# A change to a kernel

A Trainium2 kernel in Tile. Each change is traced through the code before it is run; then its result is given, and at the end why.

## The inputs

From the reference program:

~~~python
kernel_name = 'mk_gnn_preln_d1_gnn_r8_42dbf4'
_drawn_inputs = setup_inputs
def setup_inputs(seed: int=0):
    np.random.seed(seed)
    _w = jnp.asarray
    def _rec_inputs():
        import jax
        import jax.numpy as jnp
        _gk = jax.random.key(seed)
        x = -0.0003713 + 1 * jax.random.normal(jax.random.fold_in(_gk, 1), (12500, 128), jnp.float32)
        src = jax.random.randint(jax.random.fold_in(_gk, 2), (200000,), 0, 12500, jnp.int32)
        dst = jax.random.randint(jax.random.fold_in(_gk, 3), (200000,), 0, 12500, jnp.int32)
        _o = jnp.argsort(dst, stable=True)
        src = src[_o]
        dst = dst[_o]
        edge_weight = jax.random.uniform(jax.random.fold_in(_gk, 12), (200000,), jnp.float32, 0.0, 0.999999)
        return (x, src, dst, edge_weight)
    x, src, dst, edge_weight = _rec_inputs()
    def _L0_gnn_setup():
        import jax
        import jax.numpy as jnp
        import numpy as np
        N = 12500
        D = 128
        M = 200000
        TOPK = 16
        DECAY_LAMBDA = 1.0
        key = jax.random.key(seed)
        ks = jax.random.split(key, 7)
        scale = 1.0 / np.sqrt(D)
        return {'node_feats': jax.random.normal(ks[0], (N, D), jnp.float32), 'edge_index': jax.random.randint(ks[1], (2, M), 0, N, dtype=jnp.int64), 'edge_dt': jax.random.uniform(ks[2], (M,), jnp.float32), 'W_self': jax.random.normal(ks[3], (D, D), jnp.float32) * scale, 'W_msg': jax.random.normal(ks[4], (D, D), jnp.float32) * scale, 'W_Q': jax.random.normal(ks[5], (D, D), jnp.float32) * scale, 'W_K': jax.random.normal(ks[6], (D, D), jnp.float32) * scale}
    _L0_gnn_all = _L0_gnn_setup()
    _L0_gnn_in = {k: v for k, v in _L0_gnn_all.items() if k in ('W_self', 'W_msg', 'W_Q', 'W_K')}
    del _L0_gnn_all
    return {'x': x, 'src': src, 'dst': dst, 'edge_weight': edge_weight, 'L0_gnn_W_self': _L0_gnn_in['W_self'], 'L0_gnn_W_msg': _L0_gnn_in['W_msg'], 'L0_gnn_W_Q': _L0_gnn_in['W_Q'], 'L0_gnn_W_K': _L0_gnn_in['W_K']}
def setup_inputs(seed=0):
    import zlib
    import numpy as np
    out = dict(_drawn_inputs(seed))
    spreads = {}
    factors = {}
    for name, (base, spread) in spreads.items():
        noise = np.random.default_rng([zlib.crc32(name.encode()), seed]).standard_normal(out[name].shape)
        drawn = base * np.exp(spread * noise) if base else spread * noise
        out[name] = jnp.asarray(drawn.astype(out[name].dtype))
    for name, factor in factors.items():
        out[name] = (out[name] * factor).astype(out[name].dtype)
    return out
~~~

## The kernel

This version passes the check below. Parts that the changes do not touch are left out, as marked.

~~~python
import math
from contextlib import ExitStack
import concourse.bass as bass
import concourse.tile as tile
from concourse import mybir
from concourse.bass import ds
from concourse.masks import make_identity
from concourse._compat import with_exitstack
F32 = mybir.dt.float32
BF16 = mybir.dt.bfloat16
I32 = mybir.dt.int32
U32 = mybir.dt.uint32
U8 = mybir.dt.uint8
AF = mybir.ActivationFunctionType
OP = mybir.AluOpType
AX = mybir.AxisListType
SP = mybir.EngineType.SP
ACT = mybir.EngineType.Activation
PSUM = bass.MemoryType.PSUM
P = 128
TOPK = 16
EPS = 1e-5
NEG = -(2.0 ** 120)
FLOOR = -(2.0 ** 119)
GC = 12
NQ = 4
QC = GC // NQ
QN = P // NQ
SQ = 32
HALO = 64
QE = QC * P
HW = QE + HALO
WB = -(-HW // P)
CPR = 14
GPR = 2
MID = QN // 2 - 1
BIG = 2.0 ** 110
CUT = -(2.0 ** 75)
LOW = -(2.0 ** 126)
LEAST, MOST = 2.0 ** -30, 4.0
RAW = 6
XRUN = 5
HB = 9
QB = 4
LATE = 11
FIRST_OFF, FIRST_COLS = 15, 11
ACT_COLS = (0, 0, 0, 0, 0)
DVE_COLS = (0, 0, 0, 0, 0, 0, 0)
TABLE_AT = 105440
SG = 2
AHEAD = 6
BN = 512
BT = BN // P
REACH = 64
MQ = REACH + QN // 2
MA = 2 * REACH + QN
def largest_divisor(n, most):
    return max(d for d in range(1, most + 1) if n % d == 0)
def bc(ap, n):
    return ap.unsqueeze(2).to_broadcast([ap.shape[0], ap.shape[1], n])
def upper(ap):
    return ap.bitcast(BF16).rearrange("p (n two) -> p n two", two=2)[:, :, 1]
# ... lines 63 to 75 left out
):
    nc = tc.nc
    N, D = x.shape
    (M,) = src.shape
    assert D == P and N >= BN and M < 1 << 24
    NT = -(-N // P)
    LAST = N - (NT - 1) * P
    CH = -(-M // P)
    G = -(-CH // GC)
    U = NQ * G
    NL = N * QE // M
    assert NL * M == N * QE
    NB = -(-N // BN)
    assert (CH - GC * (G - 1)) % QC == 0
    UV = -(-M // QE)
    RW = CPR * P
    RR = -(-CH // CPR)
    RF = M // RW
    REM = M - RF * RW
    assert RR <= P and RF > 1 and (REM == 0 or REM >= P)
    CW = max(GC * (G + 1), RR * CPR)
    DW = GPR * GC * P
    DR = -(-G // GPR)
    DL = HALO + DW + P
    DF = M // DW
    DK = DF if M > DF * DW else DF - 1
    NW = GPR * NQ
    assert DR <= P and DK > 1 and DK * DW + P <= M and DK == DR - 1
    RG, FG = 4, 2
    assert DR * GPR % RG == 0
    const = ctx.enter_context(tc.tile_pool(name="const", bufs=1))
    dram = ctx.enter_context(tc.tile_pool(name="dram", bufs=1, space=bass.MemoryType.DRAM))
    psum = ctx.enter_context(tc.tile_pool(name="psum", bufs=1, space=PSUM))
    h_tab = dram.tile([N, D], F32, name="h_tab")
    m_rows = dram.tile([DR * GPR, NQ * 2 * HW], BF16, name="m_rows")
    h_edges = dram.tile([M, D], F32, name="h_edges")
    d_tab = dram.tile([RR * RW], F32, name="d_tab")
    a_tab = dram.tile([RR * RW], I32, name="a_tab")
    def bank(tag, bufs):
        return psum.tile([P, 512], F32, tag=tag, bufs=bufs, name=tag)
    ident = const.tile([P, P], F32, name="ident")
    ones = const.tile([P, 1], F32, name="ones")
    nvec = const.tile([P, 1], F32, name="nvec")
    nmod = const.tile([P, 1], F32, name="nmod")
    apart = const.tile([2 * NQ + 1, P], BF16, name="apart")
    rels = [const.tile([2 * NQ + 1, RG * HW], BF16, name=f"rels{i}") for i in range(2)]
    qh = [const.tile([P, NQ * QN], F32, name=f"qh{i}") for i in range(QB)]
    wt = [const.tile([P, WB * P], F32, name=f"wt{i}") for i in range(2)]
    wT = [const.tile([P, WB * P], F32, name=f"wT{i}") for i in range(2)]
    acc = [psum.tile([P, 2, P], F32, name=f"acc{k}") for k in range(2)]
    a_qk = const.tile([P, P], F32, name="a_qk")
    wselfT = const.tile([P, P], F32, name="wselfT")
    wmsgT = const.tile([P, P], F32, name="wmsgT")
    idx_all = const.tile([P, CW], I32, name="idx_all")
    row_i = const.tile([1, U], I32, name="row_i")
    any_i = const.tile([1, 1], I32, name="any_i")
    uns = const.tile([1, 1], F32, name="uns")
    rows_pool = ctx.enter_context(tc.tile_pool(name="rows", bufs=1))
    own = [min(GC, CH - GC * g) for g in range(G)]
    per_pass = sum(ACT_COLS) + sum(DVE_COLS)
    off = [0] * G
    for n, g in enumerate(range(FIRST_OFF, G - LATE)):
        off[g] = (n + 1) * per_pass // P - n * per_pass // P
        assert own[g] == GC and off[g] < QC
    in_turn = [(g, k) for g in range(G) for k in range(P * off[g])]
    begins = {g: FIRST_COLS + n // per_pass for n, (g, k) in enumerate(in_turn) if k == 0}
    for n, (g, k) in enumerate(in_turn):
        assert FIRST_COLS + n // per_pass <= g - 3
    T = [{} for _ in range(G)]
    def gather(g, j0, j1, index, table=h_tab):
        if j0 == 0:
            T[g]["hs"] = rows_pool.tile([P, GC, D], F32, name="hs", bufs=HB)
        for j in range(j0, j1):
            d = nc.gpsimd.indirect_dma_start(
                out=T[g]["hs"][:, j, :], out_offset=None, in_=table[0:N, :],
                in_offset=bass.IndirectOffsetOnAxis(ap=index(j), axis=0))
        return d
    AT_ONCE = 32
    SYNC = mybir.DependencyInfo(mybir.DependencyClass.Sync, mybir.DependencyReason.DATA)
    pe = {}
    def gathers_begun(gs, table, after=None):
        for g in gs:
            d = gather(g, 0, 1, lambda j: idx_all[:, GC * g + j:GC * g + j + 1], table)
            if after is not None:
                tc.add_manual_dep(d.ins, after.ins.name, SYNC, reason="behind a step of x's norms")
            gather(g, 1, own[g], lambda j: idx_all[:, GC * g + j:GC * g + j + 1], table)
    def mm(*args, **how):
        pe["last"] = nc.tensor.matmul(*args, **how)
    def turn(*args):
        pe["last"] = nc.tensor.transpose(*args)
    def gather_next(g):
        gather(g, 0, own[g] - off[g], lambda j: idx_all[:, GC * g + j:GC * g + j + 1])
    def row_stats(pool, rows, n, name, between=lambda: None):
        st = pool.tile([rows.shape[0], n, 6], F32, bufs=1, name=f"st{name}")
# ... lines 170 to 174 left out
        sm = pool.tile([rows.shape[0], n], F32, bufs=1, name=f"sm{name}")
        dm = pool.tile([rows.shape[0], n], F32, bufs=1, name=f"dm{name}")
        rs = pool.tile([rows.shape[0], n], F32, bufs=1, name=f"rs{name}")
# ... lines 178 to 186 left out
    def normed(rows, n0, n1, rs, sm):
        if n0 == 0:
            nc.vector.reciprocal(rs, rs)
            nc.vector.scalar_tensor_tensor(sm, sm, -0.5, rs, op0=OP.mult, op1=OP.mult)
        for t in range(n0, n1):
            norms.append(nc.scalar.activation(rows[:, t, :], rows[:, t, :], AF.Relu, bias=sm[:, t:t + 1],
                                              scale=rs[:, t:t + 1]))
    def raw_stats(g):
        T[g]["raw"] = row_stats(rows_pool, T[g]["hs"], own[g], f"r{g % 2}")
    def raw_normed(g):
        normed(T[g]["hs"], 0, own[g], *T[g]["raw"])
    B = [{} for _ in range(NB)]
    tiles_of = lambda b: -(-(min(N, BN * (b + 1)) - BN * b) // P)
    def block_loaded(into, table, b):
        n = min(N, BN * (b + 1)) - BN * b
        full = n // P
        if full:
            nc.sync.dma_start(into[:, 0:full, :],
                              table[BN * b:BN * b + P * full, :].rearrange("(t p) d -> p t d", p=P))
        if n > P * full:
            nc.sync.dma_start(into[0:n - P * full, full, :], table[BN * b + P * full:BN * b + n, :])
    def load_h(b, table=h_tab):
        B[b]["hb"] = hb = rows_pool.tile([P, BT, D], F32, name="hb", bufs=2)
        if BN * (b + 1) > N:
            nc.vector.memset(hb, 0.0)
        block_loaded(hb, table, b)
    later = []
    order = ctx.enter_context(ExitStack())
    order.enter_context(tc.manual_schedule())
    HP = largest_divisor(N, P)
    HT = N // HP
    sizes, left = [], HT
    for n in (5, 10, 20, 25, 25, 15):
        sizes.append(min(n, left))
        left -= sizes[-1]
    sizes = [n for n in sizes + [left] if n]
    cuts = [(a, b) for a, b in ((0, HP - HP % 16), (HP - HP % 16, HP)) if a < b]
    by_part = lambda a: a[0:N, :].rearrange("(p t) d -> p t d", t=HT)
    with tc.tile_pool(name="edges", bufs=1) as ep, ExitStack() as stage:
        prep = stage.enter_context(tc.tile_pool(name="prep", bufs=1))
        src_r = ep.tile([RR, RW], I32, name="src_r")
        dst_r = ep.tile([DR, DL], I32, name="dst_r")
        ew_r = ep.tile([RR, RW], F32, name="ew_r")
        m_r = ep.tile([DR, NW, 2, HW], BF16, name="m_r")
        b_i = ep.tile([1, U], I32, name="b_i")
        bad = ep.tile([P, 4], F32, name="bad")
        row = ep.tile([1, 2, U + 1], F32, name="row")
        line = ep.tile([1, UV], F32, name="line")
        ws = [ep.tile([P, P], F32, name=f"w{k}_sb") for k in range(4)]
        def sixteens(a, b):
            m = b - (b - a) % 16
            return [(p, q) for p, q in ((a, m), (m, b)) if p < q]
        def load_rows(t, a):
            for p0, p1 in sixteens(0, RF):
                nc.sync.dma_start(t[p0:p1, 0:RW], a[p0 * RW:p1 * RW].rearrange("(p c) -> p c", c=RW))
            if REM:
                nc.sync.dma_start(t[RF:RF + 1, 0:REM], a[RF * RW:M].rearrange("(p c) -> p c", p=1))
                nc.sync.dma_start(t[RF:RF + 1, REM:RW], a[0:RW - REM].rearrange("(p c) -> p c", p=1))
        def to_columns(rows, lo, put):
            for j0 in range(0, CPR, 4):
                j1 = min(j0 + 4, CPR)
                pt = bank("t", 2)
                for j in range(j0, j1):
                    nc.tensor.transpose(pt[:, (j - j0) * RR:(j - j0 + 1) * RR],
                                        rows[:, lo + j * P:lo + (j + 1) * P], ident[0:RR, 0:RR])
                put(lambda t: t[:, j0:j1, :],
                    pt[:, 0:(j1 - j0) * RR].rearrange("e (j p) -> e j p", p=RR))
        first_i = ep.tile([P, AHEAD], I32, name="first_i")
# ... lines 255 to 262 left out
        nc.gpsimd.iota(line, pattern=[[NL, UV]], base=0, channel_multiplier=0,
                       allow_small_or_imprecise_dtypes=True)
        def load_dst():
            nc.sync.dma_start(dst_r[0:1, HALO:DL], dst[0:DW + P].rearrange("(p c) -> p c", p=1))
            for p0, p1 in sixteens(1, DK):
                nc.sync.dma_start(dst_r[p0:p1, :],
                                  bass.AP(dst.tensor, dst.offset + p0 * DW - HALO, [[DW, p1 - p0], [1, DL]]))
            nc.sync.dma_start(dst_r[DK:DK + 1, 0:HALO + M - DK * DW],
                              dst[DK * DW - HALO:M].rearrange("(p c) -> p c", p=1))
        xs, t = [], 0
        for i, n in enumerate(sizes):
            xg = prep.tile([HP, n, D], F32, name=f"xg{i}")
# ... lines 275 to 301 left out
        def finish(i):
            t0, n, xg = xs[i]
            normed(xg, 0, n, *stat[i])
            for a, b in cuts:
                nc.sync.dma_start(by_part(h_tab)[a:b, t0:t0 + n, :], xg[a:b])
            for node, g in pace.items():
                if t0 <= node < t0 + n:
                    gathers_begun((g,), x, norms[node])
        pace = {5: 1, 35: 2, 68: 3, 92: 4}
        first, count = row[:, 0, 0:U], row[:, 1, 0:U]
        side = ep.tile([P, NQ + 1], F32, name="side")
        lane = ep.tile([P, NQ], F32, name="lane")
        form = ep.tile([P, 2 * NQ + 1], F32, name="form")
        dst_f = dst_r.bitcast(F32)
        near = m_r[:, :, 0, :]
        def lanes_made():
# ... lines 318 to 327 left out
            mid = ep.tile([P, 1], F32, name="mid")
# ... lines 329 to 333 left out
        def firsts_made():
            nc.vector.tensor_scalar(row[:, 0, 1:UV], b_i[:, 1:UV], 1.0, None, op0=OP.add)
            nc.vector.tensor_sub(count, row[:, 0, 1:U + 1], first)
            nc.vector.tensor_copy(row_i, first)
            nc.vector.tensor_sub(line, row[:, 0, 0:UV], line)
        def nears_begun():
            gathers_begun((5,), x, nc.scalar.copy(dst_f, dst_r))
            for w in range(NW):
                c = HALO + QE * w
                nc.vector.tensor_scalar(near[:, w, :], dst_f[:, c:c + HW], dst_f[:, c - 1:c], float(MID + 1),
                                        op0=OP.subtract, op1=OP.subtract)
        def nears_made():
            nc.vector.tensor_scalar(near, near, -float(MID + 1), float(MID + 1), op0=OP.max, op1=OP.min)
        ahead = {1: lanes_made, 2: firsts_made}
        def between(i):
            if i in ahead:
                ahead[i]()
            finish(i)
        for i in range(len(xs)):
            if i + 1 < len(xs):
                stat[i + 1] = row_stats(prep, xs[i + 1][2], sizes[i + 1], f"x{i + 1}", lambda: between(i))
            else:
                raw_stats(0)
                finish(i)
        block0 = row_stats(rows_pool, B[0]["hb"], BT, "b0")
        raw_stats(1)
        nears_begun()
# ... lines 361 to 372 left out
        nc.scalar.copy(apart, pb[0:2 * NQ + 1, 0:P])
        normed(B[0]["hb"], 0, BT, *block0)
        raw_normed(1)
        fade = nc.scalar.activation(ew_r[:, 0:RW], ew_r[:, 0:RW], AF.Exp, scale=-1.0)
# ... lines 377 to 384 left out
        FP = 512
        fell = ep.tile([DR, DW // FP], F32, name="fell")
        drops = ep.tile([DR, DW], BF16, name="drops")
# ... lines 388 to 393 left out
        spill = ep.tile([DR, NW], F32, name="spill")
        ends_at = lambda c: dst_f[:, c:c + DW - QE + 1:QE]
        c = HALO + QE
        nc.vector.tensor_tensor(spill, ends_at(c - 1), ends_at(c + HALO), op=OP.is_equal)
        nc.vector.tensor_reduce(bad[0:DR, 2:3], spill, axis=AX.X, op=OP.add)
        nc.vector.tensor_reduce(bad[0:DR, 1:2], fell, axis=AX.X, op=OP.add)
        ends = ep.tile([RR, 2], F32, name="ends")
        nc.vector.tensor_reduce(ends[:, 0:1], ew_r[:, 0:RW], axis=AX.X, op=OP.min)
        nc.vector.tensor_reduce(ends[:, 1:2], ew_r[:, 0:RW], axis=AX.X, op=OP.max)
        nc.vector.tensor_scalar(ends[:, 0:1], ends[:, 0:1], LEAST, None, op0=OP.is_lt)
        nc.vector.tensor_scalar(ends[:, 1:2], ends[:, 1:2], MOST, None, op0=OP.is_gt)
        nc.vector.tensor_add(bad[0:RR, 0:1], ends[:, 0:1], ends[:, 1:2])
        flags = ep.tile([1, 4], F32, name="flags")
        nc.vector.tensor_reduce(flags[:, 0:1], count, axis=AX.X, op=OP.max)
        nc.vector.tensor_scalar(flags[:, 0:1], flags[:, 0:1], float(QN - 1), None, op0=OP.is_gt)
        nc.vector.tensor_tensor(line, line, line, op=OP.mult)
# ... lines 410 to 412 left out
        badc = rows_pool.tile([P, 4], F32, name="badc")
        nc.vector.tensor_copy(badc, bad)
    def all_checked():
        pb = bank("t", 2)
        nc.tensor.matmul(pb[0:1, 0:4], lhsT=ones, rhs=badc, start=True, stop=True)
        total = rows_pool.tile([1, 1], F32, name="total")
        nc.vector.tensor_reduce(total, pb[0:1, 0:4], axis=AX.X, op=OP.add)
        nc.vector.tensor_scalar(any_i, total, 1.0, None, op0=OP.min)
        nc.vector.tensor_scalar(uns, pb[0:1, 1:2], 1.0, None, op0=OP.min)
    later += [all_checked]
    def to_out(pool, po, hT_cols, agg, rden, x_t):
        agn = pool.tile([P, D], F32, name="agn")
        nc.scalar.activation(agn, agg, AF.Copy, scale=rden)
        nc.tensor.transpose(po[:, 0:P], agn, ident)
        aggT = pool.tile([P, P], F32, name="aggT")
        nc.scalar.copy(aggT, po[:, 0:P])
        nc.tensor.matmul(po[:, P:2 * P], lhsT=hT_cols, rhs=wselfT, start=True, stop=False)
        nc.tensor.matmul(po[:, P:2 * P], lhsT=aggT, rhs=wmsgT, start=False, stop=True)
        o = pool.tile([P, D], F32, name="o")
        nc.vector.scalar_tensor_tensor(o, po[:, P:2 * P], 0.0, x_t, op0=OP.max, op1=OP.add)
        return o
    def softmax_rest(pool, v16):
        top = pool.tile([P, 1], F32, name="top")
        nc.vector.tensor_scalar(top, v16[:, 0:1], FLOOR, None, op0=OP.max)
        nm = pool.tile([P, 1], F32, name="nm")
        nc.vector.tensor_scalar(nm, top, -1.0, None, op0=OP.mult)
        e16 = pool.tile([P, TOPK], F32, name="e16")
        den = pool.tile([P, 1], F32, name="den")
        nc.scalar.activation(e16, v16, AF.Exp, bias=nm, accum_out=den)
        rden = pool.tile([P, 1], F32, name="rden")
        nc.vector.tensor_scalar(rden, den, 0.25, None, op0=OP.max)
        nc.vector.reciprocal(rden, rden)
        return top, e16, rden
    with tc.tile_pool(name="win", bufs=2) as win:
        starts = {}
        table = win.tile([P, NB * BN], F32, name="table", bufs=1)
        def behind(d, product):
            if product is not None:
                tc.add_manual_dep(d.ins, product.ins.name, SYNC, reason="behind the last of some products")
        def starts_known(g):
            n = min(SG, G - g)
            valid = min(NQ * n, UV - NQ * g)
            _, found = nc.values_load_multi_w_load_instructions(
                row_i[0:1, NQ * g:NQ * g + valid], engines=[ACT], min_val=0, max_val=N,
                skip_runtime_bounds_check_because="nodes' numbers")
            for k, st in enumerate(found):
                starts[NQ * g + k] = st
        def at_window(u, base, cols):
            st = nc.s_assert_within(starts[u] - base, 0, cols - QN, skip_runtime_bounds_check_because="told by line")
            return ds(st, QN)
        windows = lambda g: own[g] // QC
        def h_turned(b):
            B[b]["ph"] = po = bank("o", 2)
            for t in range(tiles_of(b)):
                turn(po[:, t * P:(t + 1) * P], B[b]["hb"][:, t, :], ident)
        def h_out(b, by=None):
            n = tiles_of(b) * P
            B[b]["hT"] = table[:, BN * b:BN * b + BN]
            (by or nc.scalar.copy)(B[b]["hT"][:, 0:n], B[b]["ph"][:, 0:n])
        def q_made(b):
            n = tiles_of(b) * P
            B[b]["pq"] = po = bank("o", 2)
            mm(po[:, 0:n], lhsT=a_qk, rhs=B[b]["hT"][:, 0:n], start=True, stop=True)
        def q_window(b):
            if "q" not in B[b]:
                B[b]["q"] = win.tile([P, MQ + BN + MQ], F32, name="qw", bufs=4)
            return B[b]["q"]
        def q_out(b):
            n = tiles_of(b) * P
            po = B[b]["pq"]
            nc.scalar.copy(q_window(b)[:, MQ:MQ + n], po[:, 0:n])
            if b:
                nc.scalar.copy(q_window(b - 1)[:, MQ + BN:], po[:, 0:MQ])
            if b + 1 < NB:
                nc.scalar.copy(q_window(b + 1)[:, 0:MQ], po[:, BN - MQ:BN])
        def placed(g):
            if g % SG == 0:
                starts_known(g)
            for h in range(windows(g)):
                u = NQ * g + h
                b = (NL * u + QN // 2) // BN
                d = nc.scalar.copy(qh[g % QB][:, QN * h:QN * (h + 1)],
                                   B[b]["q"][:, at_window(u, BN * b - MQ, MQ + BN + MQ)])
                if h == 0 and g >= QB:
                    behind(d, T[g - QB]["scored"])
            T[g]["placed"] = d
        def load_faded(g0):
            into = win.tile([P, FG, HW], F32, name="faded")
            n = min(FG, G - g0)
            for g in range(g0, g0 + n):
                T[g]["faded"] = into[:, g - g0, :]
            whole = [k for k in range(n) if windows(g0 + k) == NQ]
            for k in [k for k in range(n) if k not in whole]:
                g = g0 + k
                nc.sync.dma_start(into[0:QN * windows(g), k, :],
                                  bass.AP(d_tab.tensor, d_tab.offset + GC * P * g, [[QE, windows(g)], [0, QN], [1, HW]]))
                nc.sync.dma_start(into[QN * windows(g):, k, :],
                                  bass.AP(d_tab.tensor, d_tab.offset + GC * P * g, [[0, P - QN * windows(g)], [1, HW]]))
            for h in range(NQ if whole else 0):
                nc.sync.dma_start(into[QN * h:QN * (h + 1), 0:len(whole), :],
                                  bass.AP(d_tab.tensor, d_tab.offset + GC * P * g0 + QE * h,
                                          [[0, QN], [GC * P, len(whole)], [1, HW]]))
        def load_rels(g):
            if g % RG == 0:
                d = nc.sync.dma_start(rels[g // RG % 2][0:2 * NQ, :].rearrange("k (g c) -> k g c", g=RG),
                                  m_rows[g:g + RG, :].rearrange("g (k c) -> k g c", k=2 * NQ))
                if g >= 2 * RG:
                    behind(d, T[g - RG - 1]["scored"])
            if g % FG == 0:
                load_faded(g)
        def numbers_loaded(g):
            T[g]["numbers"] = t = win.tile([1, P * off[g]], I32, name="numbers", bufs=3)
            T[g]["cols"] = win.tile([P, P * off[g]], F32, name="cols", bufs=5)
            e = (GC * (g + 1) - off[g]) * P
            nc.sync.dma_start(t, a_tab[e:e + P * off[g]].rearrange("(o p) -> o p", o=1))
        def at_byte(st):
            return nc.s_assert_within(st - TABLE_AT, 0, 4 * (N - 1),
                                      skip_runtime_bounds_check_because="four times a node's number")
        class Stream:
            def __init__(self, engine, copy, first, ns):
                self.engine, self.copy, self.first, self.ns = engine, copy, first, ns
                self.known = []
            def begin(self, i):
                n = (i - FIRST_COLS) * per_pass + self.first
                self.left = in_turn[n:n + sum(self.ns)] if n >= 0 else []
            def know(self, slot):
                mine, self.left = self.left[:self.ns[slot]], self.left[self.ns[slot]:]
                for g in sorted({g for g, k in mine}):
                    ks = [k for h, k in mine if h == g]
                    _, found = nc.values_load_multi_w_load_instructions(
                        T[g]["numbers"][0:1, ks[0]:ks[-1] + 1], engines=[self.engine], min_val=TABLE_AT,
                        max_val=TABLE_AT + 4 * (N - 1), skip_runtime_bounds_check_because="made of nodes' numbers")
                    self.known += [(g, k, st) for k, st in zip(ks, found)]
            def take(self, n=None):
                mine = self.known[:n]
                self.known = self.known[len(mine):]
                for g, k, st in mine:
                    self.copy(T[g]["cols"].bitcast(U8)[:, 4 * k:4 * k + 4], table.bitcast(U8)[:, ds(at_byte(st), 4)])
            def both(self, slot):
                self.know(slot)
                self.take()
        on_act = Stream(ACT, nc.scalar.copy, 0, ACT_COLS)
        on_dve = Stream(mybir.EngineType.DVE, nc.vector.tensor_copy, sum(ACT_COLS), DVE_COLS)
        def turned_begun(g):
            if "hdT" not in T[g]:
                T[g]["hdT"] = win.tile([P, GC * P], F32, name="hdT", bufs=3)
                if g == G - 1:
                    assert own[g] < GC
                    nc.vector.memset(T[g]["hdT"][:, own[g] * P:own[g] * P + HALO], 0.0)
        def edges_by_turns(g, c, m=4, by=None):
            gathered = own[g] - off[g]
            n = min(m, gathered - c)
            columned = off[g] and c + m >= own[g]
            if n > 0:
                turned_begun(g)
                pt = bank("t", 2)
                for j in range(n):
                    turn(pt[:, j * P:(j + 1) * P], T[g]["hs"][:, c + j, :], ident)
                if columned:
                    for j in range(off[g]):
                        turn(pt[:, (n + j) * P:(n + j + 1) * P], T[g]["cols"][:, j * P:(j + 1) * P], ident)
                out = by or (nc.vector.tensor_copy if c == 0 else nc.scalar.copy)
                T[g]["turned"] = out(T[g]["hdT"][:, c * P:(c + n) * P], pt[:, 0:n * P])
                if c == 0:
                    T[g]["first"] = T[g]["turned"]
                if columned:
                    T[g]["rows"] = win.tile([P, P * off[g]], F32, name="rows", bufs=4)
                    nc.vector.tensor_copy(T[g]["rows"], pt[:, n * P:(n + off[g]) * P])
                if g == 1 and c + n == GC:
                    gathers_begun((RAW + 2,), h_tab, T[g]["turned"])
        def pieces(g, h):
            a, b = QE * h, QE * (h + 1)
            cut = P * (own[g] - off[g])
            if b < P * own[g] or g == G - 1:
                out = [(0, T[g]["hdT"][:, a:b + HALO])]
            elif off[g]:
                out = [(0, T[g]["hdT"][:, a:cut])] if a < cut else []
                out += [(cut - a, T[g]["cols"]), (QE, T[g + 1]["hdT"][:, 0:HALO])]
            else:
                out = [(0, T[g]["hdT"][:, a:b]), (QE, T[g + 1]["hdT"][:, 0:HALO])]
            return out
        def scores(g, *hs):
# ... lines 595 to 597 left out
            for h in hs:
                if h == 0:
                    mm(ps[:, 0:HW], lhsT=apart, rhs=rels[g // RG % 2][:, HW * (g % RG):HW * (g % RG + 1)],
                       start=True, stop=True)
                    for what in ("placed", "turned"):
                        behind(pe["last"], T[g].get(what))
                    if NQ - 1 in hs and g + 1 < G:
                        behind(pe["last"], T[g + 1].get("first"))
                if h < windows(g):
                    for c, these in pieces(g, h):
                        mm(ps[QN * h:QN * (h + 1), c:c + these.shape[1]], lhsT=qh[g % QB][:, QN * h:QN * (h + 1)],
                           rhs=these, start=False, stop=True, skip_group_check=True)
                    T[g]["scored"] = pe["last"]
        def searched(g):
            best_begun(g)
            first_out(g)
            exps(g)
            second(g)
            second_out(g)
            weights(g)
            one_over_sum(g)
        def best_begun(g, stream=None):
            T[g]["s"] = s = win.tile([P, HW], F32, name="s", bufs=1)
            T[g]["v16"] = v16 = win.tile([P, TOPK], F32, name="v16")
            T[g]["nm"] = nm = win.tile([P, 1], F32, name="nm")
            nc.vector.tensor_tensor(s, T[g]["ps"][:, 0:HW], T[g]["faded"], op=OP.mult)
            if stream:
                stream.both(0)
            nc.vector.max(v16[:, 0:8], s)
            if stream:
                stream.both(1)
            nc.vector.tensor_scalar(nm, v16[:, 0:1], CUT, -1.0, op0=OP.max, op1=OP.mult)
        def first_out(g):
            T[g]["rest"] = rest = win.tile([P, HW], F32, name="rest", bufs=1)
            nc.vector.match_replace(rest, T[g]["v16"][:, 0:8], T[g]["s"], LOW)
        def second(g):
            nc.vector.max(T[g]["v16"][:, 8:16], T[g]["rest"])
        def second_out(g):
            nc.vector.match_replace(T[g]["rest"], T[g]["v16"][:, 8:16], T[g]["rest"], LOW)
        def exps(g):
            ps = T[g]["ps"][:, 0:HW]
            nc.scalar.activation(ps, T[g]["s"], AF.Exp, bias=T[g]["nm"])
        def weights(g):
            T[g]["den"] = den = win.tile([P, 1], F32, name="den")
            nc.vector.scalar_tensor_tensor(wt[g % 2][:, 0:HW], T[g]["rest"], LOW, T[g]["ps"][:, 0:HW],
                                           op0=OP.is_equal, op1=OP.mult, accum_out=den)
        def one_over_sum(g):
            T[g]["rden"] = rden = win.tile([P, 1], F32, name="rden", bufs=8)
            nc.vector.tensor_scalar(rden, T[g]["den"], 0.25, None, op0=OP.max)
            nc.vector.reciprocal(rden, rden)
        def weights_turned(g):
            T[g]["pw"] = pw = bank("t", 2)
            for k in range(WB):
                turn(pw[:, k * P:(k + 1) * P], wt[g % 2][:, k * P:(k + 1) * P], ident)
        def weights_out(g):
            of = lambda t, order: t.rearrange(f"p ({order} n) -> p k q n", n=QN, k=WB)
            nc.scalar.copy(of(wT[g % 2], "q k"), of(T[g]["pw"], "k q"))
        def sums(g):
# ... lines 656 to 660 left out
            parts += [(h, k) for k in range(QC + 1) for h in range(n)
                      if k < full[h] and not (h in shared and k == QC) and not (h - 1 in shared and k == 0)]
            for i, (h, k) in enumerate(parts):
                j = QC * h + k
                rows = T[g]["hs"][:, j, :] if j < own[g] else T[g + 1]["hs"][:, 0, :]
                if own[g] - off[g] <= j < own[g]:
                    at = D * (j - (own[g] - off[g]))
                    rows = T[g]["rows"][:, at:at + D]
                wide = 2 if i < len(shared) else 1
                c = WB * QN * h + QN * k
                mm(pa[QN * h:QN * (h + wide), :], lhsT=wT[g % 2][:, c:c + QN * wide], rhs=rows,
                   start=wide == 2 or not begun[h], stop=True, skip_group_check=True)
                begun[h] = True
            T[g]["summed"] = pe["last"]
            if HB <= g + HB < G:
                gather_next(g + HB)
        def means(g):
            means_begun(g)
            means_turned(g)
        def means_begun(g):
            n = QN * windows(g)
            T[g]["mean"] = mean = win.tile([P, D], F32, name="mean")
            d = nc.scalar.activation(mean[0:n, :], acc[g % 2][0:n, 0, :], AF.Copy, scale=T[g]["rden"][0:n, :])
            behind(d, T[g]["summed"])
        def means_turned(g):
            n = QN * windows(g)
            turn(acc[g % 2][:, 1, 0:n], T[g]["mean"][0:n, :], ident[0:n, 0:n])
            T[g]["mean_turned"] = pe["last"]
        def sums_out(g, between=lambda: None):
            for h in range(windows(g)):
                between()
                u = NQ * g + h
                for b in range(NB):
                    if BN * b - REACH - QN < NL * u < BN * (b + 1) + REACH:
                        if "sum" not in B[b]:
                            B[b]["sum"] = win.tile([P, MA + BN + MA], F32, name="sum", bufs=3)
                            if b == NB - 1:
                                nc.vector.memset(B[b]["sum"], 0.0)
                        d = nc.scalar.copy(B[b]["sum"][:, at_window(u, BN * b - MA, MA + BN + MA)],
                                       acc[g % 2][:, 1, QN * h:QN * (h + 1)])
        def load_x(b):
            B[b]["x"] = xb = win.tile([P, BT, D], F32, name="xb")
            if BN * (b + 1) > N:
                nc.vector.memset(xb, 0.0)
            block_loaded(xb, x, b)
        def products(b):
            B[b]["po"] = po = bank("o", 2)
            for t in range(tiles_of(b)):
                c = slice(t * P, (t + 1) * P)
                mm(po[:, c], lhsT=B[b]["hT"][:, c], rhs=wselfT, start=True, stop=False)
                mm(po[:, c], lhsT=B[b]["sum"][:, MA + t * P:MA + (t + 1) * P], rhs=wmsgT, start=False, stop=True)
        def output(b):
            n = tiles_of(b)
            B[b]["o"] = o = win.tile([P, BT, D], F32, name="o")
            nc.vector.scalar_tensor_tensor(o[:, 0:n, :], B[b]["po"][:, 0:n * P].rearrange("p (t d) -> p t d", d=D), 0.0,
                                           B[b]["x"][:, 0:n, :], op0=OP.max, op1=OP.add)
        def store(b):
            o = B[b]["stored"] = B[b]["o"]
            n = min(N, BN * (b + 1)) - BN * b
            full = n // P
            if full:
                nc.sync.dma_start(out[BN * b:BN * b + P * full, :].rearrange("(t p) d -> p t d", p=P), o[:, 0:full, :])
            if n > P * full:
                nc.sync.dma_start(out[BN * b + P * full:BN * b + n, :], o[0:n - P * full, full, :])
        def at(g, stage, *args):
            if 0 <= g < G:
                stage(g, *args)
        need_q = [-(-(BN * b - REACH - QN + 1 - NL * (NQ - 1)) // (NL * NQ)) for b in range(NB)]
        full_at = [min(G, -(-(BN * (b + 1) + REACH) // (NL * NQ))) - 1 for b in range(NB)]
        def blocks(stage, when, i):
            for b in range(NB):
                if when[b] == i:
                    stage(b)
        load_rels(0)
        h_turned(0)
        h_out(0)
        q_made(0)
        q_out(0)
        in_pass = lambda i: range(2 * i + 3, min(2 * i + 5, NB)) if i >= -1 else range(0)
        for b in in_pass(-1):
            load_h(b)
        END = G - LATE - 1
        done = {"means": [], "out": []}
        def some_means(i, g):
            while len(done["out"]) < g - 1:
                some_out(i, len(done["out"]))
            means(g)
            done["means"].append(i)
        def some_out(i, g, between=lambda: None):
            sums_out(g, between)
            done["out"].append(i)
        for i in range(-2, END + 1):
            more = i < END
            if i + 2 >= FG:
                at(i + 2, load_rels)
            for g, n in begins.items():
                if n == i + 1:
                    numbers_loaded(g)
            on_act.begin(i)
            on_dve.begin(i)
            for b in range(NB):
                if "o" in B[b] and "stored" not in B[b]:
                    store(b)
            if i >= 0:
                best_begun(i, on_dve)
                first_out(i)
                on_dve.both(2)
                exps(i)
            on_act.both(0)
            if i >= 1:
                sums(i - 1)
                means_begun(i - 1)
            on_act.both(1)
            blocks(q_out, [None] + need_q[1:], i + 3)
            if more:
                edges_by_turns(i + 2, 0, by=nc.scalar.copy)
            on_act.both(2)
            if i >= 1:
                means_turned(i - 1)
                done["means"].append(i)
            if more:
                at(i + 1, placed)
                edges_by_turns(i + 2, 4, by=nc.scalar.copy)
            on_act.both(3)
            if more and i + 1 >= 0:
                scores(i + 1, *range(NQ))
            if i >= 0:
                second(i)
                on_dve.both(3)
                second_out(i)
                on_dve.both(4)
                weights(i)
                on_dve.both(5)
                one_over_sum(i)
                weights_turned(i)
                weights_out(i)
            on_act.know(4)
            if i >= 1:
                some_out(i, i - 1, lambda: on_act.take(ACT_COLS[4] // NQ))
            on_act.take()
            if more:
                edges_by_turns(i + 2, 8, by=nc.vector.tensor_copy)
            on_dve.both(6)
            for b in in_pass(i):
                h_turned(b)
                h_out(b, nc.vector.tensor_copy)
            for b in in_pass(i + 1):
                if "hb" not in B[b]:
                    load_h(b)
            blocks(q_made, [None] + need_q[1:], i + 5)
            for b in range(NB):
                if "po" in B[b] and "o" not in B[b] and B[b]["made"] < i:
                    output(b)
                if "po" not in B[b] and full_at[b] < len(done["out"]):
                    load_x(b)
                    products(b)
                    B[b]["made"] = i
            if 0 <= i + 3 - 2 and i + 3 < RAW and i + 3 >= 2:
                raw_stats(i + 3)
                raw_normed(i + 3)
            if i > 0 and later:
                later.pop(0)()
        sums(END)
        def written(g):
            for b in range(NB):
                if full_at[b] <= g:
                    for key, stage in (("x", load_x), ("po", products), ("o", output), ("stored", store)):
                        if key not in B[b]:
                            stage(b)
        while len(done["means"]) <= END:
            some_means(END, len(done["means"]))
        while len(done["out"]) <= END:
            some_out(END, len(done["out"]))
        def begun(g):
            edges_by_turns(g, 0, 1)
        begun(END + 2)
        for g in range(END + 2, G):
            p, i, r = g - 1, g - 2, g - 2
            at(g, load_rels)
            for b in range(NB):
                if full_at[b] <= p and "x" not in B[b]:
                    load_x(b)
            early = g < G - 2
            if r > END:
                weights_turned(r)
            if r > END:
                weights_out(r)
            blocks(q_out, [None] + need_q[1:], i + 3)
            if p == END + 1:
                placed(p)
            if g == G - 1:
                placed(g)
                edges_by_turns(g, 1, 3, by=nc.scalar.copy)
            scores(p, *range(NQ))
            if g == G - 1:
                scores(g, *range(NQ))
            if r - 1 > END:
                means(r - 1)
            if r > END:
                sums(r)
            if r - 1 > END:
                sums_out(r - 1)
            if early:
                placed(g)
            searched(p)
            if g < G - 1:
                edges_by_turns(g, 1, 3, by=nc.scalar.copy)
            if r - 1 > END:
                written(r - 1)
            blocks(q_made, [None] + need_q[1:], i + 5)
            edges_by_turns(g, 4, by=nc.scalar.copy)
            if g < G - 1:
                if not early:
                    placed(g)
                begun(g + 1)
                edges_by_turns(g, 8, by=nc.vector.tensor_copy)
        p, g = G - 2, G - 1
        means(r)
        sums_out(r)
        searched(g)
        weights_turned(p)
        weights_out(p)
        sums(p)
        written(p - 1)
        weights_turned(g)
        weights_out(g)
        means(p)
        sums(g)
        sums_out(p)
        means(g)
        sums_out(g)
        written(g)
    assert not later
    order.close()
    GR = 4
    GP = largest_divisor(M // GR, P)
    GE = GR * GP
    NCHUNK = M // GE
    NB = NT + 1
    assert NCHUNK * GE == M and NB <= P
    with tc.tile_pool(name="gen", bufs=1) as gen, tc.If(nc.values_load(
            any_i[0:1, 0:1], min_val=0, max_val=1,
            skip_runtime_bounds_check_because="0 or 1") > 0):
        iot = gen.tile([P, TOPK + GE], F32, name="iot")
        nc.gpsimd.iota(iot, pattern=[[1, TOPK + GE]], base=0, channel_multiplier=0,
                       allow_small_or_imprecise_dtypes=True)
        cand = gen.tile([P, TOPK + GE], F32, name="cand")
        csrc = gen.tile([P, TOPK + GE], F32, name="csrc")
        v16 = gen.tile([P, TOPK], F32, name="v16g")
        gT = gen.tile([P, P], F32, name="gTg")
        hTt = gen.tile([P, P], F32, name="hTt")
        nid_t = gen.tile([P, 1], F32, name="nid_t")
        rows_i = gen.tile([1, 3, NT], I32, name="rows_i")
        nid_g = gen.tile([P, NT], F32, name="nid_g")
# ... lines 915 to 919 left out
        CP = largest_divisor(M, P)
        all_i = gen.tile([CP, M // CP], I32, name="gall_i")
        nc.sync.dma_start(all_i, dst.rearrange("(p c) -> p c", p=CP))
        all_f = gen.tile([CP, M // CP], F32, name="gall_f")
        nc.vector.tensor_copy(all_f, all_i)
        less = all_i.bitcast(F32)
        count = gen.tile([CP, NB], F32, name="gcount")
        for b in range(NB):
            nc.vector.tensor_scalar(less, all_f, float(P * b), None, op0=OP.is_lt)
            nc.vector.tensor_reduce(count[:, b:b + 1], less, axis=AX.X, op=OP.add)
        pb = bank("s", 2)
        nc.tensor.matmul(pb[0:1, 0:NB], lhsT=ones[0:CP, :], rhs=count, start=True, stop=True)
        row = gen.tile([1, 4, NT + 1], F32, name="grow")
        lo, hi, clo, chi = row[:, 0, 0:NT], row[:, 0, 1:NB], row[:, 1, 0:NT], row[:, 2, 0:NT]
        spread = row[:, 3, 0:1]
        nc.vector.tensor_copy(row[:, 0, 0:NB], pb[0:1, 0:NB])
        nc.vector.tensor_scalar(spread, uns, float(NCHUNK), 1.0, op0=OP.mult, op1=OP.add)
        nc.vector.tensor_scalar(clo, lo, 1.0 / GE, spread, op0=OP.mult, op1=OP.subtract)
# ... lines 938 to 940 left out
        nc.vector.tensor_scalar(chi, hi, 1.0 / GE, spread, op0=OP.mult, op1=OP.add)
        nc.vector.tensor_scalar(chi, chi, float(NCHUNK), None, op0=OP.min)
        nc.vector.tensor_copy(rows_i[:, 1, :], clo)
        nc.vector.tensor_copy(rows_i[:, 2, :], chi)
        def named_rows(put, numbers, n):
            for e in range(0, n, AT_ONCE):
                f = min(e + AT_ONCE, n)
                _, found = nc.values_load_multi_w_load_instructions(
                    numbers[0:1, e:f], engines=[SP], min_val=0, max_val=N - 1,
                    skip_runtime_bounds_check_because="nodes' numbers")
                for k, st in enumerate(found):
                    nc.sync.dma_start(put(e + k), h_tab[ds(st, 1), :])
        with tc.For_i(0, M // GP, 1) as c:
            e_1 = gen.tile([1, GP], I32, name="ge_1")
            nc.sync.dma_start(e_1, src[ds(c * GP, GP)].rearrange("(o p) -> o p", o=1))
            r_1 = gen.tile([GP, D], F32, name="gr_1")
            named_rows(lambda e: r_1[e:e + 1, :], e_1, GP)
            nc.sync.dma_start(h_edges[ds(c * GP, GP), :], r_1)
        def chunk(k):
            k = nc.s_assert_within(k, 0, NCHUNK - 1,
                                   skip_runtime_bounds_check_because="the loop ends at NCHUNK or before")
            e_w = gen.tile([GR, GP], F32, name="ge_w")
            nc.sync.dma_start(e_w, ew[ds(k * GE, GE)].rearrange("(c p) -> c p", p=GP))
            dstb = gen.tile([P, GE], I32, name="gdstb")
            nc.sync.dma_start(dstb, dst[ds(k * GE, GE)].partition_broadcast(P))
            srcb = gen.tile([P, GE], I32, name="gsrcb")
# ... lines 967 to 969 left out
            dec = gen.tile([GP, GR], F32, name="gdec")
            nc.scalar.activation(dec, pe[0:GP, 64:64 + GR], AF.Exp, scale=-1.0)
            hs = gen.tile([GP, GR, D], F32, name="ghs")
# ... lines 973 to 977 left out
            hdT = gen.tile([P, GE], F32, name="ghdT")
# ... lines 979 to 981 left out
            mask = gen.tile([P, GE], BF16, name="gmask")
# ... lines 983 to 985 left out
            at = gen.tile([P, TOPK], U32, name="gat")
            rest = gen.tile([P, TOPK + GE], F32, name="grest")
# ... lines 988 to 992 left out
            at_f = gen.tile([P, TOPK], F32, name="gat_f")
            nc.vector.tensor_copy(at_f, at)
            new = gen.tile([P, TOPK], F32, name="gnew")
# ... lines 996 to 999 left out
            nc.vector.tensor_copy(csrc[:, 0:TOPK], new)
        def known(field, T, most, engines=None):
            more = {} if engines is None else {"engines": engines}
            return nc.values_load(rows_i[0:1, field, ds(T, 1)], min_val=0, max_val=most,
                                  skip_runtime_bounds_check_because="clamped above", **more)
        with tc.For_i(0, NT, 1) as T:
            n0 = known(0, T, N - P)
            nc.vector.tensor_copy(nid_t, nid_g[:, ds(T, 1)])
            h_r = gen.tile([P, D], F32, name="gh_r")
            nc.sync.dma_start(h_r, h_tab[ds(n0, P), :])
            x_t = gen.tile([P, D], F32, name="gx_t")
# ... lines 1011 to 1018 left out
            nc.vector.memset(csrc[:, 0:TOPK], 0.0)
            with tc.For_i(known(1, T, NCHUNK), known(2, T, NCHUNK), 1) as k:
                chunk(k)
            _, e16, rden = softmax_rest(gen, cand[:, 0:TOPK])
            agg = gen.tile([P, D], F32, name="gagg")
            nc.vector.memset(agg, 0.0)
            with tc.For_i(0, TOPK, 1) as j:
                pick = gen.tile([P, 2], F32, name="gpick")
# ... lines 1027 to 1030 left out
                idx = gen.tile([1, P], I32, name="gidx16")
                nc.vector.tensor_copy(idx, pj[0:1, 0:P])
                hj = gen.tile([P, D], F32, name="ghj")
# ... lines 1034 to 1037 left out
_INS = ["x", "src", "dst", "edge_weight", "L0_gnn_W_self", "L0_gnn_W_msg", "L0_gnn_W_Q", "L0_gnn_W_K"]
def kernel(**inputs):
# ... lines 1040 to 1046 left out
    for name in _INS:
        a = _np.ascontiguousarray(inputs[name])
        arrays[f"in_{name}_dram"] = a
        args.append(nc.dram_tensor(f"in_{name}_dram", a.shape, _mybir.dt.from_np(a.dtype), kind="ExternalInput").ap())
    shape = arrays["in_x_dram"].shape
    args.append(nc.dram_tensor("out_0_dram", shape, F32, kind="ExternalOutput").ap())
# ... lines 1053 to 1057 left out
~~~

## The check

Each version is built for the chip and then run in the instruction-level simulator with its race detector on. The run must end, and the outputs must be finite and agree with the reference within bounds. A version can fail by a data race, a semaphore race, a deadlock, NaN or inf, wrong values, a read of memory that it has not written, or a refusal by the build. The simulator fills memory that was never written with NaN and refuses most reads of bytes that still belong to an earlier tile. Tile gives a tile its slot at its first write; tiles of one tag take their slots in the order in which the code first writes them, while other ready work may be reordered; a deadlock over slots is found when the kernel is built.

## Change 1, to the kernel above

~~~diff
--- before.py
+++ after.py
@@ -43,9 +43,10 @@
 HB = 9
 QB = 4
 LATE = 11
-FIRST_OFF, FIRST_COLS = 15, 11
-ACT_COLS = (0, 0, 0, 0, 0)
-DVE_COLS = (0, 0, 0, 0, 0, 0, 0)
+FIRST_OFF, FIRST_COLS = 9, 5
+PER = 4
+ACT_COLS = (12, 8, 12, 12, 26)
+DVE_COLS = (12, 13, 13, 13, 13, 13, 13)
 TABLE_AT = 105440
 SG = 2
 AHEAD = 6
@@ -134,7 +135,7 @@
     own = [min(GC, CH - GC * g) for g in range(G)]
     per_pass = sum(ACT_COLS) + sum(DVE_COLS)
     off = [0] * G
-    for n, g in enumerate(range(FIRST_OFF, G - LATE)):
+    for n, g in enumerate(range(FIRST_OFF, G - 1)):
         off[g] = (n + 1) * per_pass // P - n * per_pass // P
         assert own[g] == GC and off[g] < QC
     in_turn = [(g, k) for g in range(G) for k in range(P * off[g])]
@@ -469,6 +470,8 @@
             n = tiles_of(b) * P
             B[b]["hT"] = table[:, BN * b:BN * b + BN]
             (by or nc.scalar.copy)(B[b]["hT"][:, 0:n], B[b]["ph"][:, 0:n])
+            if n < BN:
+                nc.vector.memset(B[b]["hT"][:, n:], 0.0)
         def q_made(b):
             n = tiles_of(b) * P
             B[b]["pq"] = po = bank("o", 2)
@@ -608,13 +611,18 @@
                         mm(ps[QN * h:QN * (h + 1), c:c + these.shape[1]], lhsT=qh[g % QB][:, QN * h:QN * (h + 1)],
                            rhs=these, start=False, stop=True, skip_group_check=True)
                     T[g]["scored"] = pe["last"]
-        def searched(g):
-            best_begun(g)
+        def searched(g, stream=None):
+            behind_it = (lambda slot: stream.both(slot)) if stream else (lambda slot: None)
+            best_begun(g, stream)
             first_out(g)
+            behind_it(2)
             exps(g)
             second(g)
+            behind_it(3)
             second_out(g)
+            behind_it(4)
             weights(g)
+            behind_it(5)
             one_over_sum(g)
         def best_begun(g, stream=None):
             T[g]["s"] = s = win.tile([P, HW], F32, name="s", bufs=1)
@@ -736,8 +744,8 @@
         h_out(0)
         q_made(0)
         q_out(0)
-        in_pass = lambda i: range(2 * i + 3, min(2 * i + 5, NB)) if i >= -1 else range(0)
-        for b in in_pass(-1):
+        in_pass = lambda i: range(PER * i + PER + 1, min(PER * (i + 2) + 1, NB)) if i >= -1 else range(0)
+        for b in (1, 2):
             load_h(b)
         END = G - LATE - 1
         done = {"means": [], "out": []}
@@ -804,9 +812,8 @@
             for b in in_pass(i):
                 h_turned(b)
                 h_out(b, nc.vector.tensor_copy)
-            for b in in_pass(i + 1):
-                if "hb" not in B[b]:
-                    load_h(b)
+                if b + 2 < NB:
+                    load_h(b + 2)
             blocks(q_made, [None] + need_q[1:], i + 5)
             for b in range(NB):
                 if "po" in B[b] and "o" not in B[b] and B[b]["made"] < i:
@@ -841,13 +848,20 @@
                 if full_at[b] <= p and "x" not in B[b]:
                     load_x(b)
             early = g < G - 2
+            for c, n in begins.items():
+                if n == p and p > END + 1:
+                    numbers_loaded(c)
+            on_act.begin(p - 1 if p > END + 1 else -2)
+            on_dve.begin(p - 1 if p > END + 1 else -2)
             if r > END:
                 weights_turned(r)
             if r > END:
                 weights_out(r)
+            on_act.both(0)
             blocks(q_out, [None] + need_q[1:], i + 3)
             if p == END + 1:
                 placed(p)
+            on_act.both(1)
             if g == G - 1:
                 placed(g)
                 edges_by_turns(g, 1, 3, by=nc.scalar.copy)
@@ -862,13 +876,17 @@
                 sums_out(r - 1)
             if early:
                 placed(g)
-            searched(p)
+            on_act.both(2)
+            searched(p, on_dve)
             if g < G - 1:
                 edges_by_turns(g, 1, 3, by=nc.scalar.copy)
+            on_act.both(3)
             if r - 1 > END:
                 written(r - 1)
             blocks(q_made, [None] + need_q[1:], i + 5)
             edges_by_turns(g, 4, by=nc.scalar.copy)
+            on_act.both(4)
+            on_dve.both(6)
             if g < G - 1:
                 if not early:
                     placed(g)
@@ -890,7 +908,7 @@
         means(g)
         sums_out(g)
         written(g)
-    assert not later
+    assert not later and not on_act.known and not on_dve.known
     order.close()
     GR = 4
     GP = largest_divisor(M // GR, P)
~~~

### Trace

**Step 1. The hunks in order.**
- Constants: `FIRST_OFF, FIRST_COLS = 9, 5`, `PER = 4`, and non-zero `ACT_COLS` and `DVE_COLS`. Tags "numbers", "cols" and "rows" come to life.
- `off[g]` now runs over `range(FIRST_OFF, G - 1)`.
- `h_out`: a VectorE memset of the last block's spare columns of `table`.
- `searched`: an optional stream puts column copies between VectorE steps.
- `in_pass`: four blocks a pass instead of two. The first loads are `(1, 2)`, and `load_h(b + 2)` follows block b. Tags "hb" (2 slots) and bank "o" (2 slots) are touched.
- Tail: `numbers_loaded`, `begin` and `both` calls are added.
- The final assert also wants both `known` lists empty.

**Step 2. Sizes and the build's asserts.** CH = 1563, G = 131, own[130] = 3, QE = 384, NL = 24, NB = 25, END = 119. The ACT sum is 70 and the DVE sum 90, so per_pass = 160. With g = 9 + m, `off` runs 1, 1, 1, 2 and repeats, always below QC = 3. Groups 9 to 129 all own 12. The last column of g has n < 160(m+1), so its pass is at most 5 + m = g - 4, which satisfies `<= g - 3`. There are 151·128 = 19328 columns, and the last pass is 5 + 120 = 125.

**Step 3. Is the table full before its first read?** `in_pass(-1)` is 1..4, pass 0 is 5..8, and pass 4 is 21..24. Block 0 comes before the loop. The first copies come in pass 5. Block 24 has two tiles, so `h_out` writes 256 columns and the new memset writes the other 256. The partial tile's rows are zeroed by `nc.vector.memset(hb, 0.0)`. Every column is therefore written by the end of pass 4.

**Step 4. Does `load_h` with two "hb" slots hold?** Block 0 is read by `h_turned(0)` before block 2 takes its slot. Pass -1 then goes: turn 1, load 3, turn 2, load 4, turn 3, load 5, turn 4, load 6. Each load follows the transposes that free its slot. The `b + 2 < NB` guard ends at 24, and no block is loaded twice.

**Step 5. Can bank "o" deadlock?** `need_q[1]` = 4, so `q_made(1)` is in pass -1 and `q_out(1)` in pass 1. Its bank is held while blocks 5..8 turn in pass 0. Strict rotation would block the second of these. The earlier version had the same hold with blocks 3 and 4, where rotation would block `h_turned(4)` too, and it builds; so a free slot is taken. The four blocks then pass through the other slot, each freed by its own `h_out`. `q_made(2)` is in pass 4, after the last turns. `products(0)` is in pass 6, after `q_out(2)` in that pass.

**Step 6. Numbers, three slots.** Groups 9 and 10 begin in pass 5 and are loaded in pass 4. Group 11 begins in 6, 12 in 7, and 13 and 14 in 9. In pass 8 the live ones are 12, 13 and 14, which makes three. Group 12 reuses 9's slot, whose reads ended in pass 5. The file range ends at 12·130·128 = 199680, below M. The writer of `a_tab` is in lines left out.

**Step 7. Cols, five slots.** A group's first write is at g - 5 at the earliest, and its last read is `scores(g)` in pass g - 1. In pass i the live groups lie within i+1..i+5, at most five, and i+5 needs the slot of group i, scored in pass i - 1. Could the order of first writes invert, since DVE's slots precede ACT's? Two groups start in one pass only at offsets 0 and 128: DVE slot 0 at offset 70 opens the first, slot 4 opens the second. The order holds.

**Step 8. The tail's indices.** Main pass 119 loads begins = 120. At loop g = 121, p = 120, `begin(-2)` gives negative n and an empty list. At g = 122, p = 121, begins = 121 are loaded and stream pass 120 runs. Pass 125 runs at g = 127: 128 columns are left, 70 to ACT and 58 to DVE. Group 129 is turned at g = 129. Scores at loop g is `scores(p)`, stream pass + 1, as in the main loop, so five slots still suffice. All slots 0..4 and 0..6 are visited in each trip, so both `known` lists end empty.

**Step 9. Reads of gathered rows now missing.** Gathering for g ≥ 9 goes through `gather_next`, which leaves out the last `off[g]` chunks; `FIRST_OFF` equals HB, so no full gather meets a shortened group. `edges_by_turns(g, 8)` turns 3 + 1 or 2 + 2 chunks, 512 columns, one bank. In `pieces` for h = 3, cut - 1152 is 256 or 128, cols fill up to 384, and the halo comes from g + 1. For h = 2 the read ends at 1216, below cut ≥ 1280. `sums` replaces the missing chunks by "rows". No unwritten `hs` or `hdT` column is read by the printed lines.

**Step 10. Rows, four slots.** `rows(g)` is written in pass g - 2 and read by `sums(g)` in pass g + 1; three or fewer are live. In the tail, `sums(g - 2)` precedes the write of `rows(g)`.

**Step 11. Space.** New: numbers 3·1024, cols 5·1024, rows 4·1024, together 12288 bytes. The rest of `win`: table 51200, qw 10752, faded 7168, hdT 18432, s and rest 3584, small tiles 512, mean 1024, sum 9984, xb and o 8192, which is 110848. The total is 123136. Visible const and rows tiles plus the 16 KiB descriptor scratch come to about 105300, near `TABLE_AT = 105440`. From 105440 the end is 228576, against 229376 (224 KiB per the Trainium skill's SBUF page). It fits by about 800 bytes, if the left-out lines add little to `win`.

**Step 12. Operands, values and order.** Four-byte U8 copies are SBUF to SBUF on ScalarE and VectorE. A one-byte dtype may start anywhere by the Trainium skill's SBUF page, and 0..255 survives fp32 exactly. ACT and DVE write disjoint bytes of `cols`. ACT holds at most 26 column numbers at once besides window starts; the Trainium skill does not say how many registers that leaves. Each added wait is on work earlier in the code: numbers one pass ahead, cols slots one pass back. In `best_begun` the stream follows a multiply that already needs `scores(i)`, so it adds no cycle.

**Step 13. Weighing.** No printed line gives a fault. The riskiest new access is the dynamic read of `table` into `cols`; it is closed by the pass-4 end of `in_pass`. What remains is the 800-byte margin, the register count and the unseen `a_tab` lines. The forecast is that the check is passed.

Verdict before the run: it passes the check (chance of passing: 80 in 100).

### Result

The version passed the check. It also gave the right result on a Trainium2 chip.

## Why change 1 passed

A near version deadlocked:

~~~text
DeadlockException: Deadlock detected!
Tile hb_2116 (needed by I-2117, InstMemset from kernel.py::212) is waiting for a slot of tag 'hb' (without tag= or offset=, a tile's tag is its name) of pool 'rows' (bufs=2); all of that tag's slots are held by hb_2112, hb_2114.
Tile hs_2945 (needed by I-2948, InstDMACopy from kernel.py::150) is waiting for a slot of tag 'hs' (without tag= or offset=, a tile's tag is its name) of pool 'rows' (bufs=9); all of that tag's slots are held by hs_1087, hs_1328, hs_1533, hs_1701, hs_1854, hs_1993, hs_2306, hs_827, hs_911.
If the tiles on a line above must be live at the same time, raise bufs= for their tag or give some of them another tag.
[cut]
~~~

From that version to this one:

~~~diff
--- before.py
+++ after.py
@@ -44,6 +44,6 @@
 QB = 4
 LATE = 11
-FIRST_OFF, FIRST_COLS = 10, 6
-PER = 3
+FIRST_OFF, FIRST_COLS = 9, 5
+PER = 4
 ACT_COLS = (12, 8, 12, 12, 26)
 DVE_COLS = (12, 13, 13, 13, 13, 13, 13)
@@ -471,4 +471,6 @@
             B[b]["hT"] = table[:, BN * b:BN * b + BN]
             (by or nc.scalar.copy)(B[b]["hT"][:, 0:n], B[b]["ph"][:, 0:n])
+            if n < BN:
+                nc.vector.memset(B[b]["hT"][:, n:], 0.0)
         def q_made(b):
             n = tiles_of(b) * P
@@ -744,5 +746,5 @@
         q_out(0)
         in_pass = lambda i: range(PER * i + PER + 1, min(PER * (i + 2) + 1, NB)) if i >= -1 else range(0)
-        for b in in_pass(-1):
+        for b in (1, 2):
             load_h(b)
         END = G - LATE - 1
@@ -811,7 +813,6 @@
                 h_turned(b)
                 h_out(b, nc.vector.tensor_copy)
-            for b in in_pass(i + 1):
-                if "hb" not in B[b]:
-                    load_h(b)
+                if b + 2 < NB:
+                    load_h(b + 2)
             blocks(q_made, [None] + need_q[1:], i + 5)
             for b in range(NB):
@@ -849,8 +850,8 @@
             early = g < G - 2
             for c, n in begins.items():
-                if n == p + 1:
+                if n == p and p > END + 1:
                     numbers_loaded(c)
-            on_act.begin(p)
-            on_dve.begin(p)
+            on_act.begin(p - 1 if p > END + 1 else -2)
+            on_dve.begin(p - 1 if p > END + 1 else -2)
             if r > END:
                 weights_turned(r)
~~~

The place most easily broken is `hb`, with two slots. For the last block, `load_h` first runs `nc.vector.memset(hb, 0.0)`, so a missing slot holds up VectorE, not just a DMA queue.

The line that keeps it right is `load_h(b + 2)`, placed after `h_turned(b)` and `h_out` of block b. Block 24 is requested only after the code has turned block 22, so its memset waits on PE work traced earlier.

In the near version, PER = 3 makes `in_pass(6)` blocks 22, 23 and 24, and `for b in in_pass(i + 1)` loads all three at the end of pass 5. Blocks 22 and 23 fill the slots, likely hb_2112 and hb_2114. The memset I-2117 of hb_2116 waits for `h_turned(22)`, which stands in pass 6 behind `weights_turned(6)`. That needs `weights(6)` on VectorE, behind the memset: a cycle. The waiting hs_2945 is likely a consequence, since its slots come free through later `sums`.

The rule comes from the code order and the message: under `tc.manual_schedule()`, an engine's write must not need a slot freed only by work that depends on that engine's later instructions. Here `order.enter_context(tc.manual_schedule())` keeps VectorE's instructions in the order of the code.

The trace in hindsight. The forecast was right. Step 4 decided it: it walks turn, load, turn, load, and each load follows the transposes that free its slot. It did not single out the VectorE memset of block 24, where the near version locked, but its order covers that block. 

Step 5 rested on an inference about how free slots are taken, step 11 on an approximate base and unseen lines, step 12 on an unstated register count, and step 6 on the left-out writer of `a_tab`. The pass settles that the build finds space, registers and slots, and that values agree; the 800-byte margin itself is not measured.

To carry over. When a change alters how far ahead blocks are loaded into a two-slot tag, check each block's first write, especially a memset of a partial block on an in-order compute engine. The slot it needs should be freed by work traced before it, not by work that needs that engine's later instructions.
